# A change to a kernel

A Trainium2 kernel in raw Bass. Each change is traced through the code before it is run; then its result is given, and at the end why.

## The inputs

From the reference program:

~~~python
kernel_name = 'mk_early_fusion_embed_d4_tok_img1024_r4_ca3ba5'
~~~

The reference program's inputs, by name, type and shape:

~~~text
x: float32 [16, 3, 96, 96]
x_txt: int32 [16, 32]
L0_tok_W: float32 [256, 768]
L0_tok_b: float32 [256]
L0_tok_cls_token: float32 [1, 1, 256]
L0_tok_pos_embedding: float32 [1, 37, 256]
L0_txt_emb: float32 [8000, 256]
L0_txt_pos_emb: float32 [1024, 256]
L0_txt_A_diag: float32 [4, 64]
L0_txt_B: float32 [4, 256, 64]
L0_txt_C: float32 [4, 64, 256]
L0_txt_D: float32 [4, 256, 256]
L0_txt_w1: float32 [4, 256, 1024]
L0_txt_b1: float32 [4, 1024]
L0_txt_w2: float32 [4, 1024, 256]
L0_txt_b2: float32 [4, 256]
L0_txt_ln1_s: float32 [4, 256]
L0_txt_ln1_b: float32 [4, 256]
L0_txt_ln2_s: float32 [4, 256]
L0_txt_ln2_b: float32 [4, 256]
L0_txt_lnf_s: float32 [256]
L0_txt_lnf_b: float32 [256]
L0_attn_norm_w: float32 [256]
L0_attn_norm_b: float32 [256]
L0_attn_in_proj_w: float32 [1024, 256]
L0_attn_conv_w: float32 [512, 1, 4]
L0_attn_conv_b: float32 [512]
L0_attn_x_proj_w: float32 [33, 512]
L0_attn_dt_w: float32 [512, 1]
L0_attn_dt_b: float32 [512]
L0_attn_A_log: float32 [512, 16]
L0_attn_D_skip: float32 [512]
L0_attn_out_proj_w: float32 [256, 512]
L0_ffn_router_w0: float32 [256, 32]
L0_ffn_wg0: float32 [32, 256, 128]
L0_ffn_wu0: float32 [32, 256, 128]
L0_ffn_wd0: float32 [32, 128, 256]
L0_ffn_router_w1: float32 [256, 32]
L0_ffn_wg1: float32 [32, 256, 128]
L0_ffn_wu1: float32 [32, 256, 128]
L0_ffn_wd1: float32 [32, 128, 256]
L1_attn_c_attn_w: float32 [256, 768]
L1_attn_c_attn_b: float32 [768]
L1_attn_c_proj_w: float32 [256, 256]
L1_attn_c_proj_b: float32 [256]
L1_ffn_fast_b: float32 [16, 16]
L1_ffn_w_fc: float32 [1024, 256]
L1_ffn_w_proj: float32 [256, 1024]
L1_ffn_u: float32 [1024, 16]
L1_ffn_v: float32 [16, 256]
L1_ffn_gate: float32 []
L2_attn_Wq_w: float32 [256, 256]
L2_attn_Wq_b: float32 [256]
L2_attn_Wk_w: float32 [256, 256]
L2_attn_Wk_b: float32 [256]
L2_attn_Wv_w: float32 [256, 256]
L2_attn_Wv_b: float32 [256]
L2_attn_Wo_w: float32 [256, 256]
L2_attn_Wo_b: float32 [256]
L2_ffn_ln_gamma: float32 [256]
L2_ffn_ln_beta: float32 [256]
L2_ffn_fc1_q: int32 [256, 1024]
L2_ffn_fc1_scales: float32 [2, 1024]
L2_ffn_fc1_bias: float32 [1024]
L2_ffn_fc2_q: int32 [1024, 256]
L2_ffn_fc2_scales: float32 [8, 256]
L2_ffn_fc2_bias: float32 [256]
L3_attn_Wq: float32 [256, 256]
L3_attn_bq: float32 [256]
L3_attn_Wk: float32 [256, 256]
L3_attn_bk: float32 [256]
L3_attn_Wv: float32 [256, 256]
L3_attn_bv: float32 [256]
L3_attn_Wo: float32 [256, 256]
L3_attn_bo: float32 [256]
L3_ffn_router_w: float32 [8, 256]
L3_ffn_w1: float32 [256, 2048]
L3_ffn_w2: float32 [2048, 256]
~~~

## The kernel

This version passes the check below. Parts that the changes do not touch are left out, as marked.

~~~python
from contextlib import ExitStack, contextmanager
import numpy as np
import concourse.bass as bass
from concourse import mybir
ALU = mybir.AluOpType
ACT = mybir.ActivationFunctionType
F32 = mybir.dt.float32
BF16 = mybir.dt.bfloat16
I32 = mybir.dt.int32
AX_X = mybir.AxisListType.X
P = 128
D = 256
KD = D // P
BATCH = 16
PATCHES = 36
TEXT = 32
SEQ = 1 + PATCHES + TEXT
N = BATCH * SEQ
NCH = 3
CW = N // NCH
# ... lines 21 to 23 left out
LAYERS = 4
STATE = 64
FF = 1024
DI = 512
DS = 16
HEADS = 16
HD = D // HEADS
HPC = P // HD
EASY = 32
EPS = 1e-5
NEG = -1e30
# ... lines 35 to 41 stand in the diff
NROWT = N // ROWT
NWIDE_T = -(-N // P)
MAX_BLOCKS = 98
MAX_ROUNDS = 25
TABLE = 4 * (MAX_ROUNDS + 2)
LANDED = ("patches_0", "patches_1", "patches_2", "positions", "text_input", "tokens", "state_mix", "up", "down", "layer_vectors", "pick", "masks", "scan", "attention1",
          "ternary", "attention2", "dequantised", "attention3", "mixture3")
E0, E3 = 32, 8
ROUTE_AT = {"tri": (0, ROWT, ROWT), "ones": (96, P, P), "iota": (224, P, ROWT), "token": (352, NROWT, ROWT),
# ... lines 51 to 53 left out
for _name, _n in (
    ("tok_b", 2), ("cls", 2), ("lnf_s", 2), ("lnf_b", 2), ("norm_w", 2), ("norm_b", 2), ("conv_b", 4),
# ... lines 56 to 61 left out
LVEC = {"ln1_s": 0, "ln1_b": 2, "ln2_s": 4, "ln2_b": 6, "b1": 8, "b2": 16, "A": 18}
NLVEC = 19
# ... lines 64 to 66 left out
def stage(nc, *names):
    base, other = SEM0 + SEMS * Turn.now, SEM0 + SEMS * (1 - Turn.now)
    Turn.now = 1 - Turn.now
    with ExitStack() as held:
        sems = [held.enter_context(nc.semaphore(name=n, num=base + i)) for i, n in enumerate(names)]
        with nc.Block() as block:
            nc.gpsimd.sem_clear(range(other, other + SEMS))
# ... lines 74 to 81 left out
class Mem:
    def __init__(self, nc):
        sb = lambda name, shape, dt=F32: nc.alloc_sbuf_tensor(name, shape, dt)
        self.h = sb("h", [P, KD, N])
        self.xn = sb("xn", [P, KD, N])
        self.s1 = sb("s1", [P, KD, N])
        self.s2 = sb("s2", [P, KD, N])
        self.s3 = sb("s3", [P, KD, N])
        self.big1 = sb("big1", [P, 8, N])
        self.big2 = sb("big2", [P, 8, N])
        self.wa = sb("wa", [P, 8192])
        self.wb = sb("wb", [P, 6144])
        self.routers = sb("routers", [P, KD * (2 * E0 + E3)])
        self.mask1 = sb("mask1", [P, ALL_W])
        self.mask2 = sb("mask2", [SEQ, SEQ])
        self.mask3 = sb("mask3", [P, TOP_W])
        self.mask3_bf = sb("mask3_bf", [P, TOP_W], BF16)
        self.mask3_twice = sb("mask3_twice", [P, NDROP * SEQ])
        self.drop_limit = sb("drop_limit", [P, NDROP * 8])
        self.head_of = sb("head_of", [P, HPC])
        self.vec = sb("vec", [P, NVEC])
        self.lvec = sb("lvec", [P, NLVEC])
        self.mean_w = sb("mean_w", [P, P])
        self.ones = sb("ones", [P, P])
        self.ident = sb("ident", [P, P])
        self.small = sb("small", [P, 2048])
        self.parts = sb("parts", [P, 2, N], BF16)
        self.pick = sb("pick", [P, 32 * P], BF16)
        self.ident_bf = sb("ident_bf", [P, P], BF16)
        self.order = sb("order", [ROWT, E0])
        self.idx = sb("idx", [P, 4], I32)
        self.ps = nc.alloc_psum_tensor("ps", [P, 8 * BANK], F32)
        self.ps_bf = self.ps[:, :].bitcast(BF16)
        self.landed = {name: nc.alloc_semaphore("landed_" + name, num=GATHER_SEM + 86 + i)
                       for i, name in enumerate(LANDED)}
    def v(self, name, k=0):
        c = VEC[name][0] + k
        return self.vec[:, c:c + 1]
    def bank(self, b, n=BANK, rows=P):
        return self.ps[0:rows, b * BANK:b * BANK + n]
def fetch(sp, m, name, *pairs):
    for dst, src in pairs:
        sp.dma_start(dst, src).then_inc(m.landed[name], 16)
class Products:
    def __init__(self, w, n_out, drain, landed, on="scalar", hidden=None, second_w=None, second_drain=None,
                 second_landed=None, behind=None, beside=None, table=None):
        self.w, self.n_out, self.drain, self.landed, self.on = w, n_out, drain, landed, on
# ... lines 129 to 141 stand in the diff
    RING = (1, 2, 6, 7)
    SOURCE = (3, 4, 5, 6, 7, 2)
    PAIRS = ((3, 4), (5, 0), (3, 4))
    VAR, SPREAD, QUARTERS, ROWS = 3, 128, 4, 32
    quarter = chunks[0][1] // QUARTERS
    inv = [m.small[:, 32 + c * quarter:32 + (c + 1) * quarter] for c in range(n_ch)]
    inner_inv = [m.small[:, 640 + c * quarter:640 + (c + 1) * quarter] for c in range(n_ch)]
    spread_at = lambda c: m.ps[:, (VAR + c) * BANK + SPREAD:(VAR + c) * BANK + SPREAD + chunks[c][1]]
    with stage(nc, "mean_ready", "centred", "squared", "var_ready", "std_ready", "inv_ready", "scaled", "normed",
               "product_ready", "product_taken", "drain_step", "second_ready", "second_taken", "second_step",
               "inner_std", "inner_ready", "inner_spread", "inner_taken", "beside_ready", "spread_ready", *(("source_ready", "source_added", "source_step") if source else ()),
               *(behind[0] if behind else ())) as (
# ... lines 154 to 156 left out
        source_ready, source_added, source_step = more_sems[:3] if source else (None, None, None)
        behind_sems = more_sems[3:] if source else more_sems
# ... lines 159 to 163 left out
        def spread_inner(pe, c):
# ... lines 165 to 167 left out
            spread(inner_inv[c], m.bank(0, chunks[c][1])).then_inc(inner_spread, 1)
        def take_inner(act, c):
            o, n = chunks[c]
            act.wait_ge(inner_spread, c + 1)
            nc.scalar.copy(sq[:, 1, o:o + n], m.bank(0, n)).then_inc(inner_taken, 1)
        def mean(pe, c):
            o, n = chunks[c]
            if source:
                pe.wait_ge(source_added, KD * (c + 1))
            for k in range(KD):
                ins = nc.tensor.matmul(m.bank(c, n), m.mean_w[:, :], src(k, o, n), start=k == 0, stop=k == KD - 1)
            ins.then_inc(mean_ready, 1)
        def variance(pe, c):
            o, n = chunks[c]
            for k in range(KD):
                pe.wait_ge(squared, KD * c + k + 1)
                for q in range(QUARTERS):
                    rows = slice(q * ROWS, (q + 1) * ROWS)
                    ins = nc.tensor.matmul(m.ps[rows, (VAR + c) * BANK:(VAR + c) * BANK + quarter],
                                           m.mean_w[:, rows], sq[:, k, o + q * quarter:o + (q + 1) * quarter],
                                           start=k == 0, stop=k == KD - 1)
            ins.then_inc(var_ready, 1)
        def spread_out(pe, c):
            pe.wait_ge(inv_ready, c + 1)
# ... lines 192 to 200 stand in the diff
                ins.then_inc(source_ready, 1)
        def products(pe):
            def first(c, js):
                o, n = chunks[c]
                pe.wait_ge(normed, KD * (c + 1))
                for j in js:
                    g = c * then.n_out + j
                    if g >= 4:
                        pe.wait_ge(product_taken, g - 3)
                    for k in range(KD):
                        ins = nc.tensor.matmul(m.bank(RING[g % 4], n), then.w(k, j), dst(k, o, n), start=k == 0,
                                               stop=k == KD - 1)
                    ins.then_inc(product_ready, 1)
                if twice and j == then.n_out - 1:
                    spread_inner(pe, c)
            def second(c):
                o, n = chunks[c]
                pe.wait_ge(product_taken, then.n_out * (c + 1))
                if twice and c == 1:
                    pe.wait_ge(inner_taken, n_ch)
                if c >= 2:
                    pe.wait_ge(second_taken, KD * (c - 1))
                for j in range(KD):
                    for k in range(then.n_out):
                        ins = nc.tensor.matmul(m.bank(PAIRS[c][j], n), then.second_w(k, j),
                                               then.hidden[:, k, o:o + n], start=k == 0, stop=k == then.n_out - 1)
                    ins.then_inc(second_ready, 1)
            every = range(then.n_out)
            if source:
                pe.wait_ge(*then.landed)
                if gamma:
                    keep_warm(nc, m, 7, 3)
                    spread_out(pe, 1)
                    variance(pe, 2)
                    first(0, every[0:2])
                else:
                    first(0, every[0:1])
                    spread_out(pe, 1)
                    variance(pe, 2)
                    first(0, every[1:2])
                spread_out(pe, 2)
                first(0, every[2:])
            elif gamma or spread_first:
                keep_warm(nc, m, 7, 5)
                pe.wait_ge(*then.landed)
                first(0, every)
            else:
                pe.wait_ge(*then.landed)
                first(0, every[0:2])
                spread_out(pe, last)
                first(0, every[2:])
            if not then.second_w:
                for c in range(1, n_ch):
                    first(c, every)
                return
            pe.wait_ge(*then.second_landed)
            for c in range(1, n_ch):
                first(c, every)
                second(c - 1)
# ... lines 260 to 266 stand in the diff
                source_products(2)
                mean(pe, 1)
                variance(pe, 0)
                mean(pe, 2)
                keep_warm(nc, m, 7, 1)
                spread_out(pe, 0)
                variance(pe, 1)
                if not then:
                    spread_out(pe, 1)
                    variance(pe, 2)
                    keep_warm(nc, m, 7, 2)
                    spread_out(pe, 2)
            else:
                for c in range(n_ch):
                    mean(pe, c)
                for c in range(n_ch):
                    keep_warm(nc, m, 7, 2)
                    variance(pe, c)
                    if c:
                        keep_warm(nc, m, 7, 1)
                        spread_out(pe, c - 1)
                keep_warm(nc, m, 7, 6 if twice else 2)
                if gamma or spread_first or not then:
                    spread_out(pe, last)
            if then:
                products(pe)
            elif twice:
                for c in range(n_ch):
                    keep_warm(nc, m, 7, 2)
                    spread_inner(pe, c)
            if not then and not behind:
# ... lines 298 to 306 stand in the diff
                    ahead(sp)
                if then and then.behind:
                    sp.wait_ge(product_ready, then.n_out * n_ch)
                    then.behind(sp)
        def take_first(eng):
            link = linker(eng, drain_step)
            for c, (o, n) in enumerate(chunks):
                for j in range(then.n_out):
                    g = c * then.n_out + j
                    eng.wait_ge(product_ready, g + 1)
                    then.drain(j, o, n, m.bank(RING[g % 4], n), link).then_inc(product_taken, 1)
                if twice:
                    take_inner(eng, c)
        if beside:
            @block.gpsimd
            def _(pool):
                beside(pool, inner_taken, beside_ready)
        @block.scalar
        def _(act):
            def square(c):
                o, n = chunks[c]
# ... lines 328 to 330 left out
            def deviation(c):
                act.wait_ge(var_ready, c + 1)
                var = m.bank(VAR + c, quarter)
                if not twice:
                    nc.scalar.activation(inv[c], var, ACT.Sqrt, bias=m.eps[:, 0:1]).then_inc(std_ready, 1)
                    return
                nc.scalar.activation(inv[c], var, ACT.Sqrt, scale=1.0 + EPS, bias=m.eps[:, 1:2]).then_inc(std_ready, 1)
                nc.scalar.activation(inner_inv[c], var, ACT.Sqrt, bias=m.eps[:, 0:1]).then_inc(inner_std, 1)
            nc.scalar.activation(m.scrap[:, :], m.eps[:, 0:1], ACT.Sqrt, bias=m.eps[:, 0:1])
            def shift(c):
                o, n = chunks[c]
                for k in range(KD):
                    act.wait_ge(scaled, KD * c + k + 1)
                    out = dst(k, o, n)
                    a = out if twice else cen[:, k, o:o + n]
                    if fold:
                        a = a.rearrange("p (b t) -> p b t", t=fold)
                    nc.scalar.activation(out, a, ACT.Identity, scale=gamma(k), bias=beta(k)).then_inc(normed, 1)
            if source:
# ... lines 350 to 355 stand in the diff
                    shift(c)
                    if c == 1 and then:
                        nc.scalar.activation(m.scrap[:, :], m.eps[:, 0:1], then.table)
            else:
                square(0)
                for c in range(1, n_ch):
                    square(c)
                    deviation(c - 1)
                deviation(last)
                if vectors:
                    act.wait_ge(*vectors)
                for c in range(n_ch if gamma else 0):
                    shift(c)
            if then and then.on == "scalar":
                take_first(act)
            elif twice:
                for c in range(n_ch):
                    take_inner(act, c)
            if behind and behind[2]:
                behind[2](act, normed, *behind_sems)
        @block.vector
        def _(dve):
            def centre(c):
                o, n = chunks[c]
                dve.wait_ge(mean_ready, c + 1)
                for k in range(KD):
                    nc.vector.tensor_tensor(cen[:, k, o:o + n], src(k, o, n), m.bank(c, n),
                                            ALU.subtract).then_inc(centred, 1)
            def invert(c):
                dve.wait_ge(std_ready, c + 1)
                nc.vector.reciprocal(inv[c], inv[c]).then_inc(inv_ready, 1)
            def scale(c):
                o, n = chunks[c]
                dve.wait_ge(spread_ready, c + 1)
                for k in range(KD):
                    a, out = cen[:, k, o:o + n], dst(k, o, n)
                    ins = nc.vector.tensor_tensor(a if gamma and not twice else out, a, spread_at(c), ALU.mult)
                    ins.then_inc(scaled if gamma else normed, 1)
            def add_source(c):
                o, n = chunks[c]
                for j in range(KD):
                    dve.wait_ge(source_ready, KD * c + j + 1)
# ... lines 398 to 403 stand in the diff
                add_source(2)
                centre(1)
                invert(0)
                centre(2)
                scale(0)
                invert(1)
                scale(1)
                invert(2)
                scale(2)
            else:
                for c in range(n_ch):
                    centre(c)
                for c in range(n_ch):
                    invert(c)
                    if c:
                        scale(c - 1)
                scale(last)
            if twice:
                for c in range(n_ch):
                    dve.wait_ge(inner_std, c + 1)
                    nc.vector.reciprocal(inner_inv[c], inner_inv[c]).then_inc(inner_ready, 1)
            if then and then.on == "vector":
                take_first(dve)
            if then and then.beside:
                dve.wait_ge(*then.beside[0])
                then.beside[1]()
            if behind and behind[3]:
                behind[3](dve, normed, *behind_sems)
            if then and then.second_w:
                link = linker(dve, second_step)
                for c, (o, n) in enumerate(chunks):
                    if beside:
                        dve.wait_ge(beside_ready, 2 * KD * (c + 1))
                    for j in range(KD):
                        dve.wait_ge(second_ready, KD * c + j + 1)
                        then.second_drain(j, o, n, m.bank(PAIRS[c][j], n), link).then_inc(second_taken, 1)
def add_to(nc, m, dst, bias=None):
    def drain(j, o, n, acc, link):
        out = dst[:, j, o:o + n]
        if bias is None:
            return nc.vector.tensor_tensor(out, out, acc, ALU.add)
        return nc.vector.scalar_tensor_tensor(out=out, in0=acc, scalar=bias(j), in1=out, op0=ALU.add, op1=ALU.add)
    return drain
def full(t):
    return lambda k, o, n: t[:, k, o:o + n]
def setup(nc, m, d):
    rc = nc.alloc_sbuf_tensor("route_consts", [P, ROUTE_CONSTS], F32)
    m.route_consts_all = rc[:, :]
    m.route_consts = {name: rc[0:rows, c:c + n] for name, (c, n, rows) in ROUTE_AT.items()}
    m.pair_idx = nc.alloc_sbuf_tensor("pair_idx", [P, 4 * NWIDE_T], I32)[:, :]
    m.pair_wide = m.small[:, 200:200 + 8 * NWIDE_T].rearrange("p (t n) -> p t n", n=8)
    m.slot_token = nc.alloc_sbuf_tensor("slot_token", [P, TABLE], I32)[:, :]
    m.block_expert = nc.alloc_sbuf_tensor("block_expert", [1, TABLE], I32)[:, :]
    m.rounds = nc.alloc_sbuf_tensor("rounds", [1, 1], I32)[:, :]
    m.block_idx = [nc.alloc_sbuf_tensor("block_idx%d" % i, [P, 1], I32)[:, :] for i in range(4)]
    m.idle = nc.alloc_sbuf_tensor("idle", [P, 1], F32)[:, :]
    m.zeros = nc.alloc_sbuf_tensor("zeros", [P, 4 * D], F32)
    m.x_rows = nc.dram_tensor("x_rows", (N, D), F32).ap()
    m.pairs = nc.dram_tensor("pairs", (N, 8), F32).ap()
    m.pairs_landed = nc.alloc_semaphore("pairs_landed", num=GATHER_SEM + 59)
    m.y_rows = nc.dram_tensor("y_rows", (TABLE * P, D), F32).ap()
    m.y_cleared = nc.alloc_semaphore("y_cleared", num=GATHER_SEM + 58)
# ... lines 466 to 471 stand in the diff
        @block.sync
        def _(sp):
            sp.dma_start(m.vec[:, :], d["vec"]).then_inc(vectors_landed, 16)
            sp.dma_start(m.ident[:, :], d["ident"]).then_inc(vectors_landed, 16)
            fetch(sp, m, "tokens", (m.idx[:, :], d["tokens"]))
            fetch_patches(sp, m, d, 0)
            sp.wait_ge(vectors_landed, 32)
        @block.vector
# ... lines 480 to 506 left out
def patch_tokens(nc, m, d):
# ... lines 508 to 513 left out
    wrapped = nc.alloc_sbuf_tensor("wrapped", [P, 4], I32)
    gathered = nc.alloc_semaphore("gathered", num=GATHER_SEM)
    with stage(nc, "product_ready", "pos_ready", "index_step", "turned") as (
            block, product_ready, pos_ready, index_step, turned):
        @block.sync
        def _(sp):
# ... lines 520 to 524 left out
            fetch_layer(sp, m, d, "layer_vectors", 0)
            fetch_layer(sp, m, d, "state_mix", 0)
            fetch_layer(sp, m, d, "up", 0)
            fetch_layer(sp, m, d, "down", 0)
# ... lines 529 to 540 left out
        def _(act):
            act.wait_ge(m.landed["pick"], 16)
            nc.scalar.copy(m.pick[:, :], m.wb[:, 1536:1536 + 32 * P])
        @block.tensor
        def _(pe):
# ... lines 546 to 551 left out
            for part in range(2):
                pe.wait_ge(m.landed["patches_%d" % part], 32)
# ... lines 554 to 556 left out
            pe.wait_ge(m.landed["patches_2"], 32)
# ... lines 558 to 567 left out
        def _(dve):
            link = linker(dve, index_step)
            dve.wait_ge(m.landed["tokens"], 16)
# ... lines 571 to 574 left out
            dve.wait_ge(m.landed["positions"], 16)
# ... lines 576 to 590 left out
            dve.wait_ge(m.landed["text_input"], 32)
            for k in range(KD):
                dve.wait_ge(turned, k + 1)
                nc.vector.tensor_tensor(
                    x[:, k, :].rearrange("p (b t) -> p b t", t=TEXT),
                    m.bank(4 + k).rearrange("p (b t) -> p b t", t=TEXT),
                    text_pos[:, k:k + 1, :].broadcast_to([P, BATCH, TEXT]), ALU.add)
def text_rows(m):
    nt = BATCH * TEXT
    flat1 = m.big1[:, :, :].rearrange("p a b -> p (a b)")
    x = flat1[:, 0:KD * nt].rearrange("p (k n) -> p k n", k=KD)
    rows = flat1[:, 4 * KD * nt:6 * KD * nt].rearrange("p (j n) -> p j n", j=8)[:, 0:4, :]
    return x, rows
def text_input(m):
    pos = m.xn[:, 0, 0:KD * TEXT].rearrange("p (k t) -> p k t", k=KD)
    return m.idx[:, :], pos, m.s1[0:STATE, 0, 0:BATCH * TEXT]
def layer_weights(m):
    return {"B": m.wa[:, 0:KD * STATE].rearrange("p (k n) -> p k n", k=KD),
# ... lines 609 to 611 left out
            "w2": m.wa[:, 3072:3072 + 8 * D].rearrange("p (k n) -> p k n", k=8), "lvec": m.lvec[:, :]}
FETCHED = {"layer_vectors": ("lvec",), "state_mix": ("B", "Dw", "C"), "up": ("w1",), "down": ("w2",)}
def fetch_layer(sp, m, d, name, layer):
    to = layer_weights(m)
    fetch(sp, m, name, *[(to[part], d[part][layer]) for part in FETCHED[name]])
def fetch_scan(sp, m, d):
    fetch(sp, m, "scan", (m.wb[:, 0:2048], d["in_proj"]), (m.wb[:, 2048:2560], d["dt_rows"]),
          (m.wb[:, 2560:3072], d["bc_rows"]), (m.wb[:, 3072:4096], d["out_proj"]))
def text_encoder(nc, m, d):
    nt = BATCH * TEXT
    flat1 = m.big1[:, :, :].rearrange("p a b -> p (a b)")
    x, _ = text_rows(m)
    xn = flat1[:, KD * nt:2 * KD * nt].rearrange("p (k n) -> p k n", k=KD)
    cen = flat1[:, 2 * KD * nt:3 * KD * nt].rearrange("p (k n) -> p k n", k=KD)
    sq = flat1[:, 3 * KD * nt:4 * KD * nt].rearrange("p (k n) -> p k n", k=KD)
    hid = m.big2[:, :, :].rearrange("p a b -> p (a b)")[:, 0:8 * nt].rearrange("p (k n) -> p k n", k=8)
    work = (cen, sq)
    halves = [(0, nt // 2), (nt // 2, nt // 2)]
    _, _, fresh = text_input(m)
    wB, wD, wC, w1, w2 = (layer_weights(m)[name] for name in ("B", "Dw", "C", "w1", "w2"))
    decay = m.s2[0:STATE, 0, 0:nt]
    states = m.s2[0:STATE, 1, 0:nt]
# ... lines 634 to 641 stand in the diff
        def mix(pe, normed, input_ready, decay_step, scanned, mixed):
            pe.wait_ge(*landed("state_mix"))
            keep_warm(nc, m, 7, 5)
            pe.wait_ge(normed, KD * len(halves))
            for k in range(KD):
                ins = nc.tensor.matmul(m.bank(1, nt, STATE), wB[:, k, :], xn[:, k, :], start=k == 0, stop=k == KD - 1)
            ins.then_inc(input_ready, 1)
            for j in range(KD):
                for k in range(KD):
                    nc.tensor.matmul(m.bank((2, 7)[j], nt), wD[:, k, j * P:j * P + P], xn[:, k, :], start=k == 0,
                                     stop=False)
            pe.wait_ge(scanned, 1)
            for j in range(KD):
                nc.tensor.matmul(m.bank((2, 7)[j], nt), wC[:, j * P:j * P + P], states, start=False,
                                 stop=True).then_inc(mixed, 1)
        def rate(act, normed, input_ready, decay_step, scanned, mixed):
            nc.scalar.activation(a, m.lvec[0:STATE, L["A"]:L["A"] + 1], ACT.Sigmoid).then_inc(decay_step, 1)
        def scan(dve, normed, input_ready, decay_step, scanned, mixed):
            dve.wait_ge(decay_step, 1)
            nc.vector.tensor_scalar(decay, fresh, a, None, ALU.mult).then_inc(decay_step, 1)
            dve.wait_ge(decay_step, 2)
            dve.wait_ge(input_ready, 1)
            nc.vector.tensor_tensor_scan(states, decay, m.bank(1, nt, STATE), 0.0, ALU.mult,
                                         ALU.add).then_inc(scanned, 1)
            for j in range(KD):
# ... lines 667 to 695 stand in the diff
        k = min(base + n, (at // BANK + 1) * BANK) - at
        yield at, at - base, k
        at += k
def clear_results(sp, m):
    sp.dma_start(m.y_rows.rearrange("(p j r) n -> p j (r n)", p=P, r=4),
                 m.zeros[:, :].unsqueeze(1).broadcast_to([P, TABLE // 4, 4 * D])).then_inc(m.y_cleared, 16)
def selective_scan(nc, m, d):
    x2 = m.s3
    xi, z = m.big1[:, 0:4, :], m.big1[:, 4:8, :]
# ... lines 705 to 710 left out
    layernorm(nc, m, full(m.h), full(x2), CHUNKS, lambda k: m.v("norm_w", k), lambda k: m.v("norm_b", k),
              twice=True, ahead=lambda sp: clear_results(sp, m))
# ... lines 713 to 715 left out
    DT_BANKS, BC_BANKS, Z_RING = (4, 5, 6), (7, 0, 1), (2, 3, 4, 5, 6, 7, 0, 1)
    with stage(nc, "x_ready", "x_taken", "conv_step", "conv_ready", "xc_ready", "inner_ready", "dt_ready", "bc_ready",
# ... lines 718 to 722 left out
        def _(pe):
# ... lines 724 to 735 left out
            pe.wait_ge(m.landed["scan"], 16 * 4)
# ... lines 737 to 746 left out
            for g in range(4 * NCH):
                if 2 <= g < 5:
                    pe.wait_ge(dt_copied, g - 1)
                elif 5 <= g < 8:
                    pe.wait_ge(head_ready, g - 4)
                elif g >= 8:
# ... lines 753 to 767 left out
        def _(act):
            def take_x(k):
                for c, (o, n) in enumerate(CHUNKS):
                    acc = m.bank((NCH * k + c) % 8, n)
                    act.wait_ge(x_ready, NCH * k + c + 1)
                    nc.scalar.activation(xi[:, k, o:o + n], acc, ACT.Copy)
                    nc.scalar.activation(xc[:, k, o:o + n], acc, ACT.Identity, scale=m.v("conv_w", 4 * k + 3),
                                         bias=m.v("conv_b", k)).then_inc(x_taken, 1)
# ... lines 776 to 787 left out
            for k in range(4):
                nc.scalar.activation(low[k], dt, ACT.Abs, scale=m.v("dt_w", k),
                                     bias=m.v("dt_b", k)).then_inc(abs_ready, 1)
            c = VEC["A_log"][0]
            nc.scalar.activation(neg_a, m.vec[:, c:c + 64], ACT.Exp).then_inc(exp_ready, 1)
            for k in range(4):
                act.wait_ge(abs_ready, k + 1)
                nc.scalar.activation(low[k], low[k], ACT.Exp, scale=-1.0).then_inc(exp_ready, 1)
            for k in range(4):
                act.wait_ge(exp_ready, k + 2)
                nc.scalar.activation(low[k], low[k], ACT.Ln, bias=1.0).then_inc(log_ready, 1)
# ... lines 799 to 803 left out
        def _(dve):
# ... lines 805 to 824 left out
            for c, (o, n) in enumerate(CHUNKS):
                dve.wait_ge(bc_ready, c + 1)
                acc, t1 = m.bank(BC_BANKS[c], n), m.parts[:, 0, o:o + n]
                head(nc.vector.tensor_copy(t1, acc))
                nc.vector.tensor_tensor(rest[:, o:o + n], acc, t1, ALU.subtract).then_inc(head_ready, 1)
# ... lines 830 to 842 left out
    PAIRS = DS // 2
    TILES = 4
# ... lines 845 to 873 left out
    with stage(nc, "cleared", "b_ready", "inflow_ready", "decay_ready", "scanned", "seen_ready", "summed", "row_ready",
# ... lines 875 to 936 left out
        def _(act):
            def rates(s):
# ... lines 939 to 950 left out
                for e in range(2):
                    c = 1200 + k * DS + 2 * i + e
                    ins = nc.scalar.activation(
                        tokens(to[:, e * width[g]:(e + 1) * width[g]])[:, :, 1:],
                        tokens(delta[:, k, at[g]:at[g] + width[g]])[:, :, 1:], ACT.Exp, scale=m.small[:, c:c + 1])
                ins.then_inc(decay_ready, 1)
            def take_rows(s):
                for r in rows_at(s):
                    g, i, b, e = rows[r]
                    act.wait_ge(row_ready, r + 1)
                    if g:
                        last = steps.index((g - 1, TILES - 1, i))
                        if b:
                            act.wait_ge(flow_ready, pooled.index(last) + 1)
                        else:
                            act.wait_ge(seen_ready, last + 1)
                    to = b_rows[:, 2 * POOLED.index(i) + e, :] if b else c_rows[:, 2 * i + e, :]
                    nc.scalar.copy(to[:, 0:width[g]], m.bank(ROW, width[g])).then_inc(row_taken, 1)
# ... lines 969 to 971 left out
            for s in range(len(steps)):
                if s + 1 < len(steps):
                    rates(s + 1)
                if s == 1:
                    for k in range(TILES):
                        nc.scalar.activation(skip[k], m.ident[:, :], ACT.Copy,
                                             scale=m.v("D_skip", k)).then_inc(skip_ready, 1)
                take_rows(s)
        @block.gpsimd
        def _(pool):
# ... lines 982 to 992 left out
            for s, (g, k, i) in enumerate(steps):
                ahead = 1 if s + 1 < PAIRS else 2
                if s + ahead in pooled:
                    make_flow(s + ahead)
# ... lines 997 to 1045 left out
    def residual(j, o, n, acc, link):
# ... lines 1047 to 1050 left out
def route(nc, m, groups, experts, w, sigmoid, meanwhile=None):
# ... lines 1052 to 1063 left out
    with stage(nc, "logits_ready", "logits_taken", "exp_ready", "route_step", "parts_ready", "turned",
# ... lines 1065 to 1068 left out
        def _(pe):
            pe.wait_ge(m.landed["masks"], 16 * 9)
# ... lines 1071 to 1090 left out
        def _(act):
            act.wait_ge(logits_taken, 1)
            nc.scalar.activation(sc, sc, ACT.Exp, scale=-1.0 if sigmoid else 1.0).then_inc(exp_ready, 1)
# ... lines 1094 to 1154 left out
def mixture0(nc, m, d, source):
    wr = m.routers[:, 0:KD * 2 * E0].rearrange("p (k n) -> p k n", k=KD)
    def ahead(sp):
        fetch_attention1(sp, m, d)
        fetch_ternary(sp, m, d)
    layernorm(nc, m, full(m.h), full(m.xn), CHUNKS, ahead=ahead, source=source)
# ... lines 1161 to 1164 left out
def dispatch(nc, m, d):
# ... lines 1166 to 1173 left out
    before = flat1[:, 3840:3840 + wide_n]
# ... lines 1175 to 1193 left out
    with stage(nc, "both_ready", "sums_ready", "step", "slots_known", "place_ready", "block_ready",
# ... lines 1195 to 1228 left out
        def _(act):
# ... lines 1230 to 1233 left out
            for t in range(NROWT):
                act.wait_ge(rows_turned, t + 1)
                nc.scalar.copy(rows[:, t, :], m.bank(4 + t % 2, D, ROWT)).then_inc(rows_taken, 1)
            for t in range(NROWT):
# ... lines 1238 to 1240 left out
                nc.scalar.activation(token_hot[t % 2], block_hot[t % 2], ACT.Copy,
                                     scale=token[:, t:t + 1]).then_inc(token_ready, 1)
# ... lines 1243 to 1318 left out
def run_blocks(nc, m, d, blocks):
    x_rows, y_rows, _, slot_token, block_expert, rounds = blocks
    ROUND = 4
# ... lines 1322 to 1327 left out
    hidden = [flat2[:, 512 + i * P:512 + (i + 1) * P] for i in range(ROUND)]
# ... lines 1329 to 1340 left out
    def all_rounds(eng, step, lead):
        for t in range(-lead, ROUND):
            step(t // ROUND, t % ROUND)
        last = eng.value_load(rounds, min_val=1, max_val=MAX_ROUNDS - 2) + 1
# ... lines 1345 to 1350 left out
    with stage(nc, "weights_0", "weights_1", "weights_2", "weights_3", "downs_0", "downs_1", "downs_2", "downs_3",
# ... lines 1352 to 1376 left out
        def _(pool):
# ... lines 1378 to 1386 left out
            last = all_rounds(pool, step, ROUND)
            for r in range(ROUND):
                pool.wait_ge(stored[r], last * 16 + 16)
        @block.tensor
        def _(pe):
# ... lines 1392 to 1408 left out
            def down(i, r):
# ... lines 1410 to 1426 left out
        def _(act):
# ... lines 1428 to 1432 left out
            def step(i, r, until=2 * ROUND):
# ... lines 1434 to 1444 left out
                if not isinstance(n, int) or n >= 0:
# ... lines 1446 to 1448 left out
                    nc.scalar.copy(y[r], m.bank(4 + r % 2, D)).then_inc(y_ready, 1)
            last = all_rounds(act, step, 1)
            store(value(last, 0, ROUND - 1), ROUND - 1)
        @block.vector
        def _(dve):
# ... lines 1454 to 1461 left out
            def step(i, r, until=2 * ROUND):
# ... lines 1463 to 1470 left out
                if r + 1 < until and (not isinstance(n, int) or n >= 0):
# ... lines 1472 to 1475 left out
                    nc.vector.tensor_tensor(hidden[r1], gated[r1], m.ps[:, at:at + P], ALU.mult).then_inc(
                        hidden_ready, 1)
            all_rounds(dve, step, 2)
def combine(nc, m, blocks):
# ... lines 1480 to 1486 left out
    w1, w2 = ternary_weights(m)
# ... lines 1488 to 1492 left out
    with stage(nc, "weighed", "sum_turned", "sum_taken", "step", "inverse_ready", "divided", "summed", "scaled",
# ... lines 1494 to 1519 left out
        def _(dve):
# ... lines 1521 to 1540 left out
            def row_scales(i):
                w, tmp, scale, width = layers[i]
# ... lines 1543 to 1585 left out
            dve.wait_ge(m.landed["ternary"], 16 * 5)
# ... lines 1587 to 1595 left out
        def _(pe):
# ... lines 1597 to 1635 left out
            pe.wait_ge(m.landed["ternary"], 16 * 5)
# ... lines 1637 to 1647 left out
def value_rows(nc, m, w_v, v):
# ... lines 1649 to 1657 left out
    def take(act, normed, rows_ready, rows_taken):
        for b in range(BATCH):
            act.wait_ge(rows_ready, b + 1)
            nc.scalar.copy(v[:, b, :], m.bank(banks[b % 4], D, SEQ)).then_inc(rows_taken, 1)
    return ("rows_ready", "rows_taken"), multiply, take, None
QN = 8
NEASY, NDROP = 4, 4
# ... lines 1665 to 1672 left out
def attend_all(nc, m, v_bias):
# ... lines 1674 to 1698 left out
    with stage(nc, "cleared", "q_half_ready", "q_out_ready", "v_out_ready", "scores_ready", "scores_taken", "max_ready", "shifted",
# ... lines 1700 to 1742 left out
        def _(pe):
            def scores(b):
                first = (b % 2) * 2
# ... lines 1746 to 1795 left out
        def _(act):
# ... lines 1797 to 1811 left out
            def take_output(b):
                act.wait_ge(out_ready, b + 1)
                for c in range(KD):
                    at = OUT * BANK + c * OUT_AT
                    nc.scalar.activation(att[:, c, batch(b)], m.ps[:, at:at + SEQ], ACT.Identity,
                                         bias=v_bias(c)).then_inc(out_taken, 1)
# ... lines 1818 to 1855 left out
def attend_top(nc, m, v_bias):
# ... lines 1857 to 1886 left out
    with stage(nc, "cleared", "q_half_ready", "room_cleared", "mask_ready", "q_out_ready", "v_out_ready", "scores_ready", "scores_taken",
# ... lines 1888 to 2018 left out
        def _(act):
            nc.scalar.copy(m.mask3_bf[:, :], m.mask3[:, :]).then_inc(mask_ready, 1)
            def take_scores(b):
# ... lines 2022 to 2024 left out
                nc.scalar.copy(score[b % 4], m.bank(SCORES + b % 2, TOP_W)).then_inc(scores_taken, 1)
# ... lines 2026 to 2043 left out
            def take_output(b):
                for c in range(KD):
                    act.wait_ge(out_ready, KD * b + c + 1)
                    nc.scalar.activation(att[:, c, batch(b)], m.bank(OUT + c, SEQ), ACT.Identity,
                                         bias=v_bias(c)).then_inc(out_taken, 1)
# ... lines 2049 to 2060 left out
        def _(dve):
# ... lines 2062 to 2079 left out
            def mark(b):
# ... lines 2081 to 2089 left out
                first, rest = [(NDROP, last_of(s))], [(NDROP, left[c])]
# ... lines 2091 to 2121 left out
def queries_and_keys(nc, m, w_q, w_k, b_q, b_k, scale, landed):
    def drain(j, o, n, acc, link):
# ... lines 2124 to 2127 left out
    return Products(lambda k, j: w_q(k, j) if j < KD else w_k(k, j - KD), 2 * KD, drain, landed, on="vector")
def fetch_attention1(sp, m, d):
    fetch(sp, m, "attention1", (m.wa[:, 0:KD * 3 * D], d["c_attn"]), (m.wa[:, 1536:2048], d["c_proj"]))
def attention1(nc, m, d):
    w = m.wa[:, 0:KD * 3 * D].rearrange("p (k n) -> p k n", k=KD)
    w_o = m.wa[:, 1536:2048].rearrange("p (k n) -> p k n", k=KD)
    layernorm(nc, m, full(m.h), full(m.xn), CHUNKS, ahead=lambda sp: fetch_attention2(sp, m, d),
              then=queries_and_keys(
# ... lines 2136 to 2138 left out
              behind=value_rows(nc, m, lambda k: w[:, k, 2 * D:3 * D], value_room(m)))
# ... lines 2140 to 2149 left out
def attention3(nc, m, d):
    w_q, w_k, w_v, w_o = qkvo(m, 4096)
    layernorm(nc, m, full(m.h), full(m.xn), CHUNKS, ahead=lambda sp: fetch_mixture3(sp, m, d),
              then=queries_and_keys(
                  nc, m, lambda k, j: w_q[:, k, j * P:j * P + P], lambda k, j: w_k[:, k, j * P:j * P + P],
                  lambda j: m.v("bq", j), lambda j: m.v("bk", j), HD ** -0.5, (m.landed["attention3"], 16 * 4)),
              behind=value_rows(nc, m, lambda k: w_v[:, k, :], value_room(m)))
    attend_top(nc, m, lambda c: m.v("bv", c))
    return projection(nc, m, w_o, lambda j: m.v("bo", j))
def attention2(nc, m, d):
    w_q, w_k, w_v, w_o = qkvo(m, 4096)
    layernorm(nc, m, full(m.h), full(m.xn), CHUNKS,
              then=queries_and_keys(
                  nc, m, lambda k, j: w_q[:, k, j * P:j * P + P], lambda k, j: w_k[:, k, j * P:j * P + P],
                  lambda j: m.v("Wq_b", j), lambda j: m.v("Wk_b", j), D ** -0.5, (m.landed["attention2"], 16 * 4)),
              behind=value_rows(nc, m, lambda k: w_v[:, k, :], value_room(m)))
# ... lines 2166 to 2175 left out
    with stage(nc, "scores_ready", "abs_ready", "step", "shifted", "exp_ready", "weights_ready", "turned",
# ... lines 2177 to 2213 left out
        def _(act):
# ... lines 2215 to 2220 left out
            def take_turned(g):
                act.wait_ge(turned, g + 1)
                nc.scalar.copy(turned_sb[g], m.bank(4 + g % 2, W, SEQ)).then_inc(turned_taken, 1)
# ... lines 2224 to 2231 left out
            for g in tiles:
# ... lines 2233 to 2236 left out
                for c in range(KD):
                    act.wait_ge(out_ready, 2 * g + c + 1)
                    nc.scalar.activation(att[:, c, g * W:(g + 1) * W], m.bank(6 + c, W), ACT.Identity,
                                         bias=m.v("Wv_b", c)).then_inc(out_taken, 1)
# ... lines 2241 to 2263 left out
def mlp(m, w1, w2, activate, add, landed, beside=None, table=None):
    return Products(lambda k, j: w1[:, k, j * P:j * P + P], 8, activate, landed, hidden=m.big2,
                    second_w=lambda k, j: w2[:, k, j * P:j * P + P], second_drain=add, second_landed=landed,
                    beside=beside, table=table)
# ... lines 2268 to 2274 left out
def ternary_mlp(nc, m, d, source):
    w1, w2 = ternary_weights(m)
# ... lines 2277 to 2280 left out
    layernorm(nc, m, full(m.h), full(m.xn), CHUNKS, ahead=lambda sp: fetch_dequantised(sp, m, d), source=source,
              then=mlp(m, w1, w2, relu_squared, add_to(nc, m, m.h), (m.landed["ternary"], 16 * 5),
                       beside=((m.landed["dequantised"], 16 * 4), lambda: dequantise(nc, m))))
# ... lines 2284 to 2291 left out
def dequantise(nc, m):
    w1, w2, s1, s2 = dequantised_input(m)
# ... lines 2294 to 2296 left out
def dequantised_mlp(nc, m, d, source):
    w1, w2, s1, s2 = dequantised_input(m)
    w1, w2 = (w.rearrange("p (k n) -> p k n", k=k) for w, k in ((w1, KD), (w2, 8)))
# ... lines 2300 to 2313 left out
    layernorm(nc, m, full(m.h), full(m.s3), CHUNKS, lambda k: m.v("gamma", k), lambda k: m.v("beta", k),
              ahead=lambda sp: fetch_attention3(sp, m, d), twice=True, beside=residual, source=source,
              then=mlp(m, w1, w2, lambda j, o, n, acc, link: nc.scalar.activation(
# ... lines 2317 to 2322 left out
def mixture3(nc, m, d, source):
    w3 = m.routers[:, KD * 2 * E0:].rearrange("p (k n) -> p k n", k=KD)
    w1, w2 = mixture3_weights(m)
    layernorm(nc, m, full(m.h), full(m.xn), CHUNKS, source=source)
# ... lines 2327 to 2330 left out
    def early_up(pe, up_ready, up_taken):
        pe.wait_ge(m.landed["mixture3"], 16 * 2)
# ... lines 2333 to 2348 left out
    hidden = [flat1[:, (2 + i) * CW:(3 + i) * CW] for i in range(2)]
    with stage(nc, "up_ready", "spread", "relu_ready", "square_ready", "hidden_ready", "hidden_used", "sum_taken") as (
            block, up_ready, spread, relu_ready, square_ready, hidden_ready, hidden_used, sum_taken):
        @block.tensor
        def _(pe):
            def up(u):
# ... lines 2355 to 2408 left out
def lay_out(i):
# ... lines 2410 to 2427 left out
    lvec = np.zeros((LAYERS, P, NLVEC), f)
# ... lines 2429 to 2487 left out
    twice = np.zeros(SEQ, f)
# ... lines 2489 to 2547 left out
~~~

## The check

Each version is built for the chip and then run in the instruction-level simulator with its race detector on. The run must end, and the outputs must be finite and agree with the reference within bounds. A version can fail by a data race, a semaphore race, a deadlock, NaN or inf, wrong values, a read of memory that it has not written, or a refusal by the build. The simulator fills memory that was never written with NaN and refuses most reads of bytes that still belong to an earlier tile.

## Change 1, to the kernel above

~~~diff
--- before.py
+++ after.py
@@ -35,7 +35,7 @@
 TAKEN = -3e38
 LIMIT = 3.3e38
 GATHER_SEM = 109
-SEMS = 24
+SEMS = 28
 SEM0 = 110
 TOPK = 32
 ROWT = 92
@@ -129,13 +129,13 @@
         self.hidden, self.second_w, self.second_drain = hidden, second_w, second_drain
         self.second_landed, self.behind, self.beside, self.table = second_landed, behind, beside, table
 class Source:
-    def __init__(self, src, w, n_in, drain):
-        self.src, self.w, self.n_in, self.drain = src, w, n_in, drain
+    def __init__(self, src, w, n_in, drain, landed=None):
+        self.src, self.w, self.n_in, self.drain, self.landed = src, w, n_in, drain, landed
 def keep_warm(nc, m, bank, products):
     for _ in range(products):
         nc.tensor.matmul(m.bank(bank), m.ident_bf[:, :], m.pick[:, 0:BANK], start=True, stop=True)
 def layernorm(nc, m, src, dst, chunks, gamma=None, beta=None, fold=None, work=None, ahead=None, vectors=None,
-              then=None, behind=None, twice=False, beside=None, source=None, spread_first=False):
+              then=None, behind=None, twice=False, beside=None, source=None, spread_first=False, at_once=None):
     cen, sq = work or (m.s1, m.s2)
     n_ch = len(chunks)
     last = n_ch - 1
@@ -192,9 +192,9 @@
             if twice:
                 pe.wait_ge(inner_std, c + 1)
             spread(inv[c], spread_at(c)).then_inc(spread_ready, 1)
-        def source_products(c):
+        def source_products(c, js=range(KD)):
             o, n = chunks[c]
-            for j in range(KD):
+            for j in js:
                 for k in range(source.n_in):
                     ins = nc.tensor.matmul(m.bank(SOURCE[KD * c + j], n), source.w(k, j), source.src(k, o, n),
                                            start=k == 0, stop=k == source.n_in - 1)
@@ -260,7 +260,23 @@
             second(last)
         @block.tensor
         def _(pe):
-            if source:
+            if source and source.landed:
+                pe.wait_ge(*source.landed)
+            if source and n_ch == 2:
+                source_products(0)
+                source_products(1, (0,))
+                mean(pe, 0)
+                source_products(1, (1,))
+                variance(pe, 0)
+                keep_warm(nc, m, 7, 1)
+                mean(pe, 1)
+                keep_warm(nc, m, 7, 1)
+                spread_out(pe, 0)
+                keep_warm(nc, m, 7, 2)
+                variance(pe, 1)
+                keep_warm(nc, m, 7, 2)
+                spread_out(pe, 1)
+            elif source:
                 source_products(0)
                 source_products(1)
                 mean(pe, 0)
@@ -298,9 +314,11 @@
                 keep_warm(nc, m, 7, 4)
             if behind:
                 behind[1](pe, normed, *behind_sems)
-        if ahead or (then and then.behind):
+        if at_once or ahead or (then and then.behind):
             @block.sync
             def _(sp):
+                if at_once:
+                    at_once(sp)
                 if source:
                     sp.wait_ge(source_ready, KD * n_ch)
                 if ahead:
@@ -350,6 +368,8 @@
                 for c in range(n_ch):
                     square(c)
                     if gamma and c == last:
+                        if vectors:
+                            act.wait_ge(*vectors)
                         shift(0)
                     deviation(c)
                 for c in range(1, n_ch if gamma else 0):
@@ -398,6 +418,16 @@
                     source.drain(j, o, n, m.bank(SOURCE[KD * c + j], n), source_link).then_inc(source_added, 1)
             if source:
                 source_link = linker(dve, source_step)
+            if source and n_ch == 2:
+                add_source(0)
+                centre(0)
+                add_source(1)
+                invert(0)
+                centre(1)
+                scale(0)
+                invert(1)
+                scale(1)
+            elif source:
                 add_source(0)
                 add_source(1)
                 centre(0)
@@ -466,6 +496,7 @@
     m.gathered = [nc.alloc_semaphore("gathered%d" % i, num=GATHER_SEM + 60 + i) for i in range(4)]
     m.fetched = [nc.alloc_semaphore("fetched%d" % i, num=GATHER_SEM + 70 + i) for i in range(16)]
     m.eps = nc.alloc_sbuf_tensor("eps", [P, 2], F32)
+    m.b2 = nc.alloc_sbuf_tensor("b2", [P, KD], F32)
     m.scrap = nc.alloc_sbuf_tensor("scrap", [P, 1], F32)
     m.share = nc.alloc_sbuf_tensor("share", [P, 4 * P], F32)
     with stage(nc, "vectors_landed", "share_cleared") as (block, vectors_landed, share_cleared):
@@ -634,8 +665,11 @@
     a = m.s1[0:STATE, 1, 0:1]
     L = LVEC
     lv = lambda name, k: m.lvec[:, L[name] + k:L[name] + k + 1]
-    chunks = [(0, nt)]
-    def encoder_layer(layer, first_ahead, last=False):
+    b2 = m.b2[:, :]
+    def second(landed):
+        return Source(full(hid), lambda k, j: w2[:, k, j * P:j * P + P], 8, add_to(nc, m, x, lambda j: b2[:, j:j + 1]),
+                      landed)
+    def encoder_layer(layer, first_ahead, first=False, last=False):
         def landed(name):
             loads = 16 * len(FETCHED[name])
             return m.landed[name], layer * loads + loads
@@ -667,29 +701,32 @@
                 dve.wait_ge(mixed, j + 1)
                 nc.vector.tensor_tensor(x[:, j, :], x[:, j, :], m.bank((2, 7)[j], nt), ALU.add)
         layernorm(nc, m, full(x), full(xn), halves, lambda k: lv("ln1_s", k), lambda k: lv("ln1_b", k), work=work,
-                  vectors=landed("layer_vectors"), ahead=first_ahead,
+                  vectors=landed("layer_vectors"), ahead=first_ahead, source=None if first else second(
+                      (m.landed["down"], layer * 16 * len(FETCHED["down"]))),
+                  at_once=None if first else lambda sp: fetch_layer(sp, m, d, "layer_vectors", layer),
                   behind=(("input_ready", "decay_step", "scanned", "mixed"), mix, rate, scan))
+        def up_drain(j, o, n, acc, link):
+            if j == 0 and o == 0:
+                nc.scalar.copy(b2, m.lvec[:, L["b2"]:L["b2"] + KD])
+            return nc.scalar.activation(hid[:, j, o:o + n], acc, ACT.Gelu, bias=lv("b1", j))
         layernorm(nc, m, full(x), full(xn), halves, lambda k: lv("ln2_s", k), lambda k: lv("ln2_b", k), work=work,
                   ahead=None if last else lambda sp: fetch_layer(sp, m, d, "state_mix", layer + 1),
                   then=Products(
                       lambda k, j: w1[:, k, j * P:j * P + P], 8,
-                      lambda j, o, n, acc, link: nc.scalar.activation(hid[:, j, o:o + n], acc, ACT.Gelu,
-                                                                      bias=lv("b1", j)),
-                      landed("up"), hidden=hid, second_w=lambda k, j: w2[:, k, j * P:j * P + P],
-                      second_drain=add_to(nc, m, x, lambda j: lv("b2", j)), second_landed=landed("down"),
+                      up_drain, landed("up"),
                       behind=None if last else lambda sp: fetch_layer(sp, m, d, "up", layer + 1)))
     def start_ahead(layer):
         def ahead(sp):
-            fetch_layer(sp, m, d, "layer_vectors", layer)
             fetch_layer(sp, m, d, "down", layer)
         return ahead
-    encoder_layer(0, lambda sp: fetch_scan(sp, m, d))
+    encoder_layer(0, lambda sp: fetch_scan(sp, m, d), first=True)
     with nc.Fori(1, LAYERS - 1) as layer:
         encoder_layer(layer, start_ahead(layer))
-    encoder_layer(LAYERS - 1, start_ahead(LAYERS - 1), True)
+    encoder_layer(LAYERS - 1, start_ahead(LAYERS - 1), last=True)
     h4 = m.h[:, :, :].rearrange("p k (b t) -> p k b t", t=SEQ)
     layernorm(nc, m, full(x), lambda k, o, n: h4[:, k, o // TEXT:(o + n) // TEXT, 1 + PATCHES:SEQ], halves,
-              lambda k: m.v("lnf_s", k), lambda k: m.v("lnf_b", k), fold=TEXT, work=work)
+              lambda k: m.v("lnf_s", k), lambda k: m.v("lnf_b", k), fold=TEXT, work=work,
+              source=second((m.landed["down"], LAYERS * 16 * len(FETCHED["down"]))))
 def pieces(base, n):
     at = base
     while at < base + n:
~~~

### Trace

1. Hunks in order.
- `SEMS` goes from 24 to 28, which moves the second semaphore window.
- `Source` gains `landed`; `layernorm` gains `at_once`.
- `source_products` gains `js`.
- PE gains a two-chunk source branch and a wait on `source.landed`.
- The sync block runs `at_once` first.
- ACT waits on `vectors` before `shift(0)` in the source branch.
- DVE gains a two-chunk source order.
- `m.b2` is new, [P, 2] F32, 8 bytes per partition.
- The text encoder moves its second MLP product out of ln2 into the next layernorm (ln1 of the following layer, or the final one). `up_drain` copies b2, and the "layer_vectors" fetch moves to `at_once`.

2. Semaphore windows. The windows are 110..137 and 138..165. The named fixed ones are `gathered` at 109, `y_cleared` at 109+58=167, `pairs_landed` at 168, 169..172, 179..194, and `landed` at 195..213. None falls in a window. The layernorm stage names 14 up to `second_step`, then 6 up to `spread_ready`, making 20. Source adds 3 and `behind` adds 4, giving 27, and 27 fits 28. With 24 it would have spilled, which explains the constant. `more_sems[3:]` gives `behind` its four. Each `Fori` iteration opens two stages, so the turn parity repeats. Closed.

3. Weights "down". Does PE read w2 before it lands, or after it is overwritten? Layer 0's load comes from `patch_tokens`, bringing the count to 16. Layer 1's ln1 waits for `layer * 16` = 16, and w2 holds layer 0. On sync, `sp.wait_ge(source_ready, KD * n_ch)` waits for 4, after all four source groups, and only then does `start_ahead` fetch layer 1 (count 32). Layer 2 waits for 32, layer 3 for 48, and the final norm for `LAYERS * 16` = 64. Each fetch is issued only after the earlier full count was met, so no two loads share the semaphore in flight. That matters because the Trainium skill's DMA page says partial counts from two flights may mix. Closed.

4. Layer vectors. `at_once` overwrites `m.lvec` at the start of ln1. The last readers are in ln2 of the previous layer (ln2 scale and bias, b1, and the b2 copy), in an earlier stage. The previous version issued this fetch at the same point with the same stage boundary before it. New readers: ACT runs `act.wait_ge(*vectors)` with `layer*16+16` before `shift(0)`, and `rate` comes later on ACT. DVE no longer reads `lvec` there; its bias is `b2`. Could the source drain still see a half-overwritten bias? `add_to(nc, m, x, lambda j: b2[:, j:j + 1])` names `m.b2`, so no.

5. `m.b2`. The writer is `nc.scalar.copy(b2, m.lvec[:, L["b2"]:L["b2"] + KD])` at j=0, o=0, once per ln2, on ACT with SBUF operands of shape [P, 2]. ACT itself waited for that layer's vectors in ln1. The copy carries no increment, but the Gelu behind it on the same queue does, and the reader is in the next stage. The previous readers (the DVE drains in ln1) sit one stage earlier than the next write. The first read is in layer 1's ln1, after layer 0's ln2. Only the activation result is returned, so `product_taken` still counts one per (c, j). Closed.

6. ln2 without the second product. `second_w` is None, so PE runs `first(0, every)`, then `first(1, every)`, and returns. Product g=4 waits for `product_taken` 1; g=15 waits for 12. ACT supplies 16. The DVE block under `then.second_w` is skipped along with its waits. Sync waits for `product_ready` 16 before loading "up". `hid` is read next by the source in a later stage, and nothing printed between writes `m.big2`.

7. Two-chunk order, run by hand.
- PE: groups (0,0) in bank 3, (0,1) in 4, (1,0) in 5; then `mean(0)` waits for `source_added` 2.
- DVE: `add_source(0)` takes `source_ready` 1 and 2; `centre(0)` takes `mean_ready` 1.
- PE: group (1,1) in bank 6 makes `source_ready` 4; `variance(0)` waits for `squared` 2, from ACT `square(0)`.
- DVE: `add_source(1)` takes 3 and 4; `invert(0)` takes `std_ready` 1 from `deviation(0)`, which ACT issues before `square(1)`.
- PE: `mean(1)` waits for `source_added` 4, and `spread_out(0)` for `inv_ready` 1.
- DVE: `centre(1)`, then `scale(0)` on `spread_ready` 1.
- ACT: `square(1)`, vectors, `shift(0)` on `scaled` 1 and 2, then `deviation(1)`.
- PE: `variance(1)` needs `squared` 4, which ACT gives before `shift(0)`; `spread_out(1)` needs `inv_ready` 2.
- DVE: `invert(1)` on `std_ready` 2, then `scale(1)`. ACT ends with `shift(1)`.

Is there a cycle where ACT sits in `shift(0)` while PE sits in `variance(1)`? `spread_out(0)` precedes `variance(1)` on PE and `scale(0)` follows `centre(1)` on DVE, so both progress. No deadlock.

8. PSUM banks. `variance(0)` rewrites bank 3 and `variance(1)` bank 4; both held source chunk 0, drained by DVE before `source_added` 2, which PE waited for in `mean(0)`. Means use banks 0 and 1. While DVE drains 5 and 6, PE writes 1, 3 or 7. `spread_at` is columns 128..383 of bank 3 or 4, 256 wide, inside 512. It is written after `inv_ready`, so after ACT read the variance there. `scale(0)` reads bank 3 while PE writes 7 and 4. In `mix`, bank 1 is reused after `normed` 4, hence after `centre(1)`. The PSUM page's rule of keeping engines apart by bank is met.

9. Data ordering in x. `centre(c)` reads x after `mean_ready`, and `mean(c)` waited for that chunk's adds, so the DVE read-after-write has a semaphore between. The Trainium skill's VectorE page warns that queue order alone does not give this. `source.drain` has one PSUM input, so it is legal. The eight `n_in` steps index `hid` 0..7 and `w2` with 8 rows.

10. Edge callers. The three-chunk sources construct `Source` without `landed`, so `if source and source.landed` skips. They fall to `elif source`, whose order is unchanged, and `source_link` is bound before either branch. The final norm has neither `then` nor `behind`: its `fold` path is served by `shift` with `last` = 1, `vectors` is None and there is no sync block. With `then` None, the table line after `shift(1)` is skipped.

11. Arithmetic is the same as before: x plus product plus b2, added before the next mean. The left-out parts (`spread`, `linker`, the stage tail) take chunk-indexed arguments already used with two chunks.

12. Weighing: no fault was found. The riskiest new access is the reload of w2 behind the moved product, closed by `sp.wait_ge(source_ready, KD * n_ch)`. Next is the bias, closed by the copy into `m.b2`. A pass is forecast; the remaining doubt lies in the unprinted stage tail.

Verdict before the run: it passes the check (chance of passing: 88 in 100).

### Result

The version passed the check. It also gave the right result on a Trainium2 chip.

## Why change 1 passed

A near version failed with a semaphore race:

~~~text
SemaphoreRace: Activation (I-706) increments semaphore 134:decay_step from 0 to 1 but is not ordered after Pool (I-565), which cleared it: on hardware the increment may land before that and be discarded.
~~~

From that version to this one:

~~~diff
--- before.py
+++ after.py
@@ -36,5 +36,5 @@
 LIMIT = 3.3e38
 GATHER_SEM = 109
-SEMS = 24
+SEMS = 28
 SEM0 = 110
 TOPK = 32
~~~

A stage's semaphore count most easily breaks this change. The `layernorm` stage names 14 semaphores through "second_step" and 6 through "spread_ready". A source adds 3 and the text encoder's `behind` adds 4. The first norm of layers 1 to 3 now has both, so it needs 27.

`stage` numbers them `base + i`, and in the same block runs `nc.gpsimd.sem_clear(range(other, other + SEMS))` on the other window. With `SEMS = 28` the windows are 110..137 and 138..165, so 27 fit and the clear misses them all.

With `SEMS = 24` they are 110..133 and 134..157. From base 110 the stage runs to 136. `input_ready` is index 23, number 133; `decay_step` is index 24, number 134, the first number that Pool clears. The message names exactly that: Activation's increment of `134:decay_step` is not ordered after Pool's clear. The increment is the one in `rate`. The rule follows from the code of `stage`; the message confirms it.

The other moves hold by a wait and a copy: `sp.wait_ge(source_ready, KD * n_ch)` keeps w2 until its products finish, and `m.b2` keeps the bias when `m.lvec` is reloaded.

The trace in hindsight. The forecast was right. Step 2 decided it: 20, 3 and 4 make 27, and 27 fits 28. Its "spilled" stops short of saying that numbers 134..136 would fall in the range Pool clears. Step 12 names the w2 reload as riskiest, while the near version broke on the window size.

Step 8 is false in "While DVE drains 5 and 6, PE writes 1, 3 or 7": `mean(1)` writes bank 1 only after `source_added` 4, when both are drained, and bank 6 may be written while 5 is drained. The banks stay disjoint.

Steps 10 and 11 rest partly on left-out lines: the other `Source` calls, `spread` and `linker`. Step 11 is also false in part: the printed calls of `linker` take an engine and a semaphore, with no chunk index. The run settles these doubts for the simulator, and the chip result was also right.

To carry over. When a change gives one stage extra semaphores from several options at once, add up the names for that combination and compare with the window size. In this kernel a spill from the lower window lands in the window that Pool clears in the same block.
